# A change to a kernel

A Trainium2 kernel in raw Bass. Each change is traced through the code before it is run; then its result is given, and at the end why.

## The inputs

The reference program's inputs, by name, type and shape:

~~~text
x: float32 [128, 64, 128]
ctx_1024: float32 [128, 64, 128]
mask_BxSxS2_ik1: int32 [128, 64, 64]
L0_attn_Wqkv_w: float32 [384, 128]
L0_attn_Wqkv_b: float32 [384]
L0_attn_out_w: float32 [128, 128]
L0_attn_out_b: float32 [128]
L0_attn_distance_decay: float32 [1]
L0_xattn_Wq: float32 [128, 128]
L0_xattn_bq: float32 [128]
L0_xattn_Wk: float32 [32, 128]
L0_xattn_bk: float32 [32]
L0_xattn_Wv: float32 [32, 128]
L0_xattn_bv: float32 [32]
L0_xattn_Wo: float32 [128, 128]
L0_xattn_bo: float32 [128]
L0_xattn_ln_g: float32 [128]
L0_xattn_ln_b: float32 [128]
L0_ffn_router_w: float32 [8, 128]
L0_ffn_router_b: float32 [8]
L0_ffn_W: float32 [8, 128, 256]
L0_ffn_V: float32 [8, 128, 256]
L0_ffn_W_out: float32 [8, 256, 128]
L1_attn_Wq: float32 [128, 1024]
L1_attn_Wk: float32 [128, 1024]
L1_attn_Wv: float32 [128, 1024]
L1_attn_Wo: float32 [1024, 128]
L1_attn_bo: float32 [128]
L1_xattn_w_cq: float32 [128]
L1_xattn_b_cq: float32 []
L1_xattn_w_c: float32 [128]
L1_xattn_b_c: float32 []
L1_xattn_w_q: float32 [128]
L1_xattn_b_q: float32 []
L1_xattn_W_l: float32 [128, 512]
L1_xattn_b_l: float32 [128]
L1_ffn_wr: float32 [128, 8]
L1_ffn_br: float32 [8]
L1_ffn_w1: float32 [8, 128, 512]
L1_ffn_b1: float32 [8, 512]
L1_ffn_w2: float32 [8, 512, 128]
L1_ffn_b2: float32 [8, 128]
~~~

## The kernel

This version passes the check below. Parts that the changes do not touch are left out, as marked.

~~~python
from contextlib import ExitStack, contextmanager
import numpy as np
import concourse.bass as bass
from concourse import mybir
F32 = mybir.dt.float32
BF16 = mybir.dt.bfloat16
I32 = mybir.dt.int32
U32 = mybir.dt.uint32
ALU = mybir.AluOpType
ACT = mybir.ActivationFunctionType
AX = mybir.AxisListType
P = 128
SEQ = 64
LN_EPS = 1e-5
RSQRT_BITS = float(0x5F3759DF)
NEG = -1e30
H0, D0 = 16, 8
GRP = 4
# ... lines 19 to 21 left out
PAIRS = 8
UNROLL = 4
GROUP = 4
PEEL = 8
class Kept:
    def __init__(self, tiles):
        self.tiles = tiles
# ... lines 29 to 42 left out
def pipeline(eng, tiles, step, lag, unroll=UNROLL, peel=PEEL):
    body = (tiles - peel) // unroll
    for i in range(peel):
        step(i, i % unroll)
    with eng.Fori(0, body) as j:
        for u in range(unroll):
            step(j * unroll + (peel + u), u)
    for i in range(peel + body * unroll, tiles + lag):
        step(i, i % unroll)
def late(t, n):
    return not isinstance(t, int) or t >= n
def has(t, tiles):
    return not isinstance(t, int) or 0 <= t < tiles
def bc(ap, axis, n):
    return ap.unsqueeze(axis).to_broadcast([*ap.shape[:axis], n, *ap.shape[axis:]])
def keep_with_stats(dve, row, kept, st, mv, kept_mv, t, st_ready, mv_ready, mv_kept):
    dve.bn_stats(st, row).then_inc(st_ready, 1)
    dve.wait_ge(st_ready, t + 1)
    dve.tensor_scalar(kept, row, 1.0, None, ALU.mult)
    dve.bn_aggr(mv, st).then_inc(mv_ready, 1)
    dve.wait_ge(mv_ready, t + 1)
    dve.tensor_scalar(kept_mv, mv, 1.0, None, ALU.mult).then_inc(mv_kept, 1)
# ... lines 65 to 68 left out
class LoadedStats:
    def __init__(self, dve, k, st, sems, half, loaded):
        self.dve, self.k, self.st, self.loaded = dve, k, st, loaded
        self.st_ready, self.mv_ready, self.newton = sems
        self.count = k.tiles // GROUP // 2
        self.first = half * self.count
    def step(self, n):
        dve, k = self.dve, self.k
        if n < self.count:
# ... lines 78 to 82 left out
            op.then_inc(self.st_ready, 1)
        if n:
            dve.wait_ge(self.st_ready, n)
            for m in range(GROUP):
                op = dve.bn_aggr(k.mean_var[:, (self.first + n - 1) * GROUP + m], self.st[:, (n - 1) % 2, m])
            op.then_inc(self.mv_ready, 1)
        if n == self.count:
            tiles = slice(self.first * GROUP, (self.first + self.count) * GROUP)
            dve.wait_ge(self.mv_ready, self.count)
# ... lines 92 to 98 left out
class GroupStats:
    def __init__(self, dve, tiles, row, all_stats, st, mv, st_ready, mv_ready, mv_kept):
        self.dve, self.groups, self.row, self.all_stats, self.st, self.mv = dve, tiles // GROUP, row, all_stats, st, mv
        self.st_ready, self.mv_ready, self.mv_kept = st_ready, mv_ready, mv_kept
    def by_row(self, g, v):
        for n in range(GROUP):
            op = self.dve.bn_stats(self.st[:, v, n], self.row[:, v, n])
        op.then_inc(self.st_ready, 1)
    def keep_and_aggregate(self, made, v):
        kept = made - 1
        if has(made, self.groups):
            self.dve.wait_ge(self.st_ready, made + 1)
            if late(made, 2):
                self.dve.wait_ge(self.mv_kept, made - 1)
        if has(kept, self.groups):
            self.dve.wait_ge(self.mv_ready, kept + 1)
            self.dve.tensor_scalar(self.all_stats[:, group(kept)], self.mv[:, 1 - v], 1.0, None, ALU.mult)\
                .then_inc(self.mv_kept, 1)
        if has(made, self.groups):
            for n in range(GROUP):
                op = self.dve.bn_aggr(self.mv[:, v, n], self.st[:, v, n])
            op.then_inc(self.mv_ready, 1)
def layer_norm_scales(dve, k, mean_var, scale, shift, newton):
    tiles = mean_var.shape[1]
    ve, square = k.ln_var[:, 0:tiles], k.ln_square[:, 0:tiles]
    count = [0]
    def op(instruction):
        count[0] += 1
        instruction.then_inc(newton, 1)
        dve.wait_ge(newton, count[0])
    op(dve.tensor_scalar(ve, mean_var[:, :, 1], LN_EPS, None, ALU.add))
    op(dve.tensor_scalar(scale.bitcast(I32), ve.bitcast(I32), -0.5, RSQRT_BITS, ALU.mult, ALU.add))
    for _ in range(3):
        op(dve.tensor_tensor(square, scale, scale, ALU.mult))
# ... lines 133 to 140 stand in the diff
    with ExitStack() as c:
        def sb(n, shape, dt=F32):
            return c.enter_context(nc.sbuf_tensor(f"{name}_{n}", shape, dt))
        def ps(n, shape):
            return c.enter_context(nc.psum_tensor(f"{name}_{n}", shape, F32))
        new_sem = c.enter_context(stage_semaphores(nc))
        def sem(n):
# ... lines 148 to 158 stand in the diff
        rec = sb("rec", [P, 2, H0])
        o_sb = sb("o", [P, 2, H0, D0])
# ... lines 161 to 207 stand in the diff
        def _(sp):
            if not cross:
                sp.dma_start(k.mask_in[:], k.in_mask.rearrange("n p s -> p n s")).then_inc(mask_loaded, 16)
                issue_loads(sp, k.later_loads, later_loaded)
                sp.wait_ge(later_loaded, 16 * len(k.later_loads))
# ... lines 213 to 219 stand in the diff
        def _(pool):
            pool.memset(vbd[:], 0.0).then_inc(setup, 1)
            pool.wait_ge(setup, 1)
            pool.memset(vbd[0:SEQ, :, :, :, 0, D0:D0 + 1], 1.0)
# ... lines 224 to 302 stand in the diff
                                       start=True, stop=True)
                mm.then_inc(o_made, 1)
            def o_transpose(t, v):
                pe.wait_ge(o_ready, t + 1)
                if late(t, 1):
                    pe.wait_ge(x_added, t)
                pe.transpose(ot_ps, o_sb[:, v % 2].rearrange("p h d -> p (h d)"), k.ident[:]).then_inc(ot_made, 1)
            def out_project(t, v):
# ... lines 311 to 422 stand in the diff
        def sb(n, shape, dt=F32):
            return c.enter_context(nc.sbuf_tensor(f"xp_{n}", shape, dt))
        new_sem = c.enter_context(stage_semaphores(nc))
        def sem(n):
            return new_sem(f"xp_{n}")
        ROWS = [P, 2, GROUP, P]
        on, ot, xb, row = sb("on", ROWS), sb("ot", ROWS), sb("xb", ROWS), sb("row", ROWS)
        st = sb("st", [P, 2, GROUP, 6])
        mv = sb("mv", [P, 2, GROUP, 2])
# ... lines 432 to 434 left out
        on_ready, ot_made, ot_ready, y_made = sem("on_ready"), sem("ot_made"), sem("ot_ready"), sem("y_made")
        newton = sem("newton")
        xb_ready, x_added, row_kept = sem("xb_ready"), sem("x_added"), sem("row_kept")
        stored = [sem(f"stored{n}") for n in range(2)]
        st_ready, mv_ready, mv_kept = sem("st_ready"), sem("mv_ready"), sem("mv_kept")
# ... lines 440 to 442 left out
        def _(pool):
            pool.memset(zero_row[:], 0.0).then_inc(zeroed, 1)
            def step(g, u):
                if late(g, 2):
                    pool.wait_ge(x_added, g - 1)
                pool.tensor_tensor(xb[:, u], k.x_res[:, group(g)], bc(k.x_bo[:], 1, GROUP), ALU.add).then_inc(xb_ready, 1)
            group_pipeline(pool, NT, step, 0)
        @block.tensor
        def _(pe):
            def step(i, u):
                if has(i, NT // GROUP):
                    pe.wait_ge(on_ready, i + 1)
                    if late(i, 2):
                        pe.wait_ge(ot_ready, i - 1)
                    for n in range(GROUP):
                        mm = pe.transpose(ps_t[u][:, n], on[:, u, n], k.ident[:])
                    mm.then_inc(ot_made, 1)
                g, v = i - 1, 1 - u
                if has(g, NT // GROUP):
                    pe.wait_ge(ot_ready, g + 1)
                    if late(g, 2):
                        pe.wait_ge(x_added, g - 1)
                    for n in range(GROUP):
                        mm = pe.matmul(ps_y[v][:, n], ot[:, v, n], k.x_wo[:], start=True, stop=True)
                    mm.then_inc(y_made, 1)
            group_pipeline(pe, NT, step, 1)
        @block.scalar
        def _(act):
            def step(i, u):
                if has(i, NT // GROUP):
                    act.wait_ge(ot_made, i + 1)
# ... lines 474 to 521 left out
def set_up(nc, k):
    NT = k.tiles
    with ExitStack() as c:
        new_sem = c.enter_context(stage_semaphores(nc))
        def sem(n):
            return new_sem(f"su_{n}")
# ... lines 528 to 531 left out
        st = c.enter_context(nc.sbuf_tensor("su_st", [P, 2, GROUP, 6], F32))
        loaded, dd_loaded = sem("loaded"), sem("dd_loaded")
        newton = sem("newton")
        dd_ready, dec, st_ready, mv_ready = sem("dd_ready"), sem("dec"), sem("st_ready"), sem("mv_ready")
# ... lines 536 to 559 left out
def router(nc, k, name, weight, bias, xn_dram, x_copy_dram):
    NT = k.tiles
    NG = NT // GROUP
    with ExitStack() as c:
        def sb(n, shape, dt=F32):
            return c.enter_context(nc.sbuf_tensor(f"{name}_{n}", shape, dt))
        new_sem = c.enter_context(stage_semaphores(nc))
        def sem(n):
            return new_sem(f"{name}_{n}")
        BUFS = 4
        xn = sb("xn", [P, BUFS, GROUP, P])
        xt = sb("xt", [P, BUFS, GROUP, P])
# ... lines 572 to 575 left out
        xn_ready, xt_made, xt_ready = sem("xn_ready"), sem("xt_made"), sem("xt_ready")
# ... lines 577 to 650 left out
def chosen_slots(nc, k, name, top, slots, w_slot):
    NT = k.tiles
    NS = slots
    with ExitStack() as c:
        def sb(n, shape, dt=F32):
            return c.enter_context(nc.sbuf_tensor(f"{name}_{n}", shape, dt))
        new_sem = c.enter_context(stage_semaphores(nc))
        def sem(n):
            return new_sem(f"{name}_{n}")
# ... lines 660 to 662 left out
        first = sb("first", [P, NT])
# ... lines 664 to 674 left out
        part = sb("part", [P, 2, top, NT])
        zeros = sb("zeros", [P, NT])
# ... lines 677 to 695 left out
        done = sem("done")
# ... lines 697 to 731 left out
            def op(instruction):
                count[0] += 1
                instruction.then_inc(done, 1)
                dve.wait_ge(done, count[0])
# ... lines 736 to 823 left out
    NT = k.tiles
    with ExitStack() as c:
        def sb(n, shape, dt=F32):
            return c.enter_context(nc.sbuf_tensor(f"m0_{n}", shape, dt))
        new_sem = c.enter_context(stage_semaphores(nc))
        def sem(n):
            return new_sem(f"m0_{n}")
# ... lines 831 to 836 left out
        st = sb("st", [P, 2, GROUP, 6])
# ... lines 838 to 841 left out
        xt_made, xt_ready, h_made, gate_ready = sem("xt_made"), sem("xt_ready"), sem("h_made"), sem("gate_ready")
        hid_ready, y_made, y_ready = sem("hid_ready"), sem("y_made"), sem("y_ready")
        newton = sem("newton")
        st_ready, mv_ready = sem("st_ready"), sem("mv_ready")
# ... lines 846 to 938 left out
def wide_head_attention(nc, k):
    NT = k.tiles
    HALF = D1 // 2
    scale = float(D1) ** -0.5
    with ExitStack() as c:
        def sb(n, shape, dt=F32):
            return c.enter_context(nc.sbuf_tensor(f"wa_{n}", shape, dt))
        def ps(n, shape):
            return c.enter_context(nc.psum_tensor(f"wa_{n}", shape, F32))
        new_sem = c.enter_context(stage_semaphores(nc))
        def sem(n):
            return new_sem(f"wa_{n}")
        xn = sb("xn", [P, 2, P])
        xt = sb("xt", [P, 2, P])
        rot = [sb(f"rot{n}", [P, H1, 2, HALF]) for n in range(2)]
        cross = [sb(f"cross{n}", [P, H1, 2, HALF]) for n in range(2)]
        qt = sb("qt", [P, 2, PAIRS, P])
        kbd = sb("kbd", [P, 2, PAIRS, 2, P])
        vbd = sb("vbd", [P, 4, 2, PAIRS, 2, D1])
        sd = sb("sd", [P, 4, H1, SEQ])
        mx = sb("mx", [P, 4, H1])
        total = sb("total", [P, 2, H1])
        rec = sb("rec", [P, 2, H1])
        pt = sb("pt", [P, 2, PAIRS, P])
        o_sb = sb("o", [P, 2, H1, D1])
        ot = sb("ot", [P, 2, PAIRS, P])
        xb = sb("xb", [P, 2, P])
        row = sb("row", [P, 2, P])
        st = sb("st", [P, 2, 6])
        rest_st = sb("rest_st", [P, 2, GROUP, 6])
        mv = sb("mv", [P, 2, 2])
        ps_p = ps("ps_p", [P, 2, 512])
        ps_t = ps("ps_t", [P, PAIRS, P])
        ps_s = ps("ps_s", [P, H1, SEQ])
        ps_o = ps("ps_o", [P, 2, 512])
        newton = sem("newton")
        rest_sums, rest_ready, rest_newton = sem("rest_sums"), sem("rest_ready"), sem("rest_newton")
        setup = sem("setup")
        xn_ready, xt_made, xt_ready = sem("xn_ready"), sem("xt_made"), sem("xt_ready")
        qk_made = [sem("q_made"), sem("k_made")]
# ... lines 979 to 982 left out
        v_made, v_ready = sem("v_made"), sem("v_ready")
        s_made, mx_ready, s_taken, p_ready = sem("s_made"), sem("mx_ready"), sem("s_taken"), sem("p_ready")
        sub_ready = sem("sub_ready")
        total_ready, rec_ready = sem("total_ready"), sem("rec_ready")
        pt_made, pt_ready = sem("pt_made"), sem("pt_ready")
        o_made, o_ready, ot_made, ot_ready = sem("o_made"), sem("o_ready"), sem("ot_made"), sem("ot_ready")
        y_made, xb_ready, x_added = sem("y_made"), sem("xb_ready"), sem("x_added")
        st_ready, mv_ready, mv_kept = sem("st_ready"), sem("mv_ready"), sem("mv_kept")
        TURNS = [("o", 4, ot_ready), ("q", 1, qk_t_ready[0]), ("p", 3, pt_ready),
# ... lines 992 to 1008 left out
                def stage(t, v):
                    pool.wait_ge(crossed[n], t + 1)
                    pool.tensor_tensor(rot[n][:], rot[n][:], cross[n][:], ALU.add).then_inc(rotated[n], 1)
# ... lines 1012 to 1031 left out
                def stage(i, t, v):
                    if n == 0:
                        pe.wait_ge(xt_ready, t + 1)
                        if late(t, 1):
                            pe.wait_ge(v_ready, t)
                    else:
                        pe.wait_ge(crossed[0], t + 1)
                    weight = (k.l1_wq, k.l1_wk)[n]
                    for half in range(2):
                        mm = pe.matmul(ps_p[:, half], xt[:, v % 2], weight[:, half * 512:(half + 1) * 512],
                                       start=True, stop=True)
                    mm.then_inc(qk_made[n], 1)
# ... lines 1044 to 1052 left out
                def stage(i, t, v):
                    pe.wait_ge(rotated[n], t + 1)
                    wait_for_turn(pe, "qk"[n], i)
                    flat = rot[n][:].rearrange("p (n h) s d -> p n (h s d)", h=2)
                    for m in range(PAIRS):
                        mm = pe.transpose(ps_t[:, m], flat[:, m], k.ident[:])
                    mm.then_inc(qk_t_made[n], 1)
# ... lines 1060 to 1157 left out
            def normalise(t, v):
                if late(t, 2):
                    dve.wait_ge(xt_made, t - 1)
                dve.tensor_scalar(xn[:, v % 2], k.x_res[:, t], k.ln_scale[:, bass.ds(t, 1)], k.ln_shift[:, bass.ds(t, 1)],
                                  ALU.mult, ALU.add).then_inc(xn_ready, 1)
            def rotate(n):
                def stage(t, v):
                    dve.wait_ge(qk_made[n], t + 1)
                    if late(t, 1):
                        dve.wait_ge(qk_t_made[n], t)
                    src = ps_p[:].rearrange("p b (h s d) -> p (b h) s d", s=2, d=HALF)
                    dve.tensor_tensor(rot[n][:].rearrange("p h s d -> p (h s) d"), src.rearrange("p h s d -> p (h s) d"),
                                      bc(k.cos[:], 1, 2 * H1), ALU.mult)
                    dve.tensor_tensor(cross[n][:, :, 0], src[:, :, 1], bc(k.neg_sin[:], 1, H1), ALU.mult)
                    dve.tensor_tensor(cross[n][:, :, 1], src[:, :, 0], bc(k.sin[:], 1, H1), ALU.mult)\
                        .then_inc(crossed[n], 1)
# ... lines 1174 to 1219 left out
def context_scores(nc, k):
    NT = k.tiles
    NG = NT // GROUP
    with ExitStack() as c:
        def sb(n, shape, dt=F32):
            return c.enter_context(nc.sbuf_tensor(f"cs_{n}", shape, dt))
        new_sem = c.enter_context(stage_semaphores(nc))
        def sem(n):
            return new_sem(f"cs_{n}")
        ROWS = [P, 2, GROUP, P]
        xn, prod, att, e = sb("xn", ROWS), sb("prod", ROWS), sb("att", ROWS), sb("e", ROWS)
        cs = sb("cs", ROWS)
        ctx_t = sb("ctx_t", ROWS)
        COLUMN = [P, 2, GROUP]
        own = sb("own", COLUMN)
        neg_mx, total, rec = sb("neg_mx", COLUMN), sb("total", COLUMN), sb("rec", COLUMN)
        ps_x = [c.enter_context(nc.psum_tensor(f"cs_x{n}", [P, GROUP, P], F32)) for n in range(2)]
        ps_s = [c.enter_context(nc.psum_tensor(f"cs_s{n}", [P, GROUP, P], F32)) for n in range(2)]
        ps_a = [c.enter_context(nc.psum_tensor(f"cs_a{n}", [P, GROUP, P], F32)) for n in range(2)]
        ctx_loaded = [sem(f"ctx_loaded{n}") for n in range(2)]
        xn_ready, prod_ready, own_ready, xt_made = sem("xn_ready"), sem("prod_ready"), sem("own_ready"), sem("xt_made")
        cs_ready, s_made, mx_ready, e_ready = sem("cs_ready"), sem("s_made"), sem("mx_ready"), sem("e_ready")
        rec_ready, att_ready, at_made, at_ready = sem("rec_ready"), sem("att_ready"), sem("at_made"), sem("at_ready")
# ... lines 1243 to 1352 left out
def token_weights(nc, k):
    NT = k.tiles
    with ExitStack() as c:
        def sb(n, shape):
            return c.enter_context(nc.sbuf_tensor(f"tw_{n}", shape, F32))
        new_sem = c.enter_context(stage_semaphores(nc))
        def sem(n):
            return new_sem(f"tw_{n}")
        e = sb("e", [NT, 2, SEQ])
        mx = sb("mx", [NT, 2])
        rec = sb("rec", [NT, 2])
        ps_m = c.enter_context(nc.psum_tensor("tw_m", [P, 512], F32))
        ps_w = c.enter_context(nc.psum_tensor("tw_w", [P, 512], F32))
        m_made, sub_ready, e_ready, w_ready, w_made, op_done = (sem(n) for n in ("m_made", "sub_ready", "e_ready", "w_ready",
                                                                              "w_made", "op_done"))
# ... lines 1368 to 1393 left out
def context_mix(nc, k):
    NT = k.tiles
    NG = NT // GROUP
    with ExitStack() as c:
        def sb(n, shape, dt=F32):
            return c.enter_context(nc.sbuf_tensor(f"cm_{n}", shape, dt))
        new_sem = c.enter_context(stage_semaphores(nc))
        def sem(n):
            return new_sem(f"cm_{n}")
        ROWS = [P, 2, GROUP, P]
        ctx, xn, xb, row = sb("ctx", ROWS), sb("xn", ROWS), sb("xb", ROWS), sb("row", ROWS)
        wb = sb("wb", ROWS)
        feat = sb("feat", [P, 2, 4, GROUP, P])
        st = sb("st", [P, 2, GROUP, 6])
        mv = sb("mv", [P, 2, GROUP, 2])
        ps_x, ps_c, ps_q, ps_z = ([c.enter_context(nc.psum_tensor(f"cm_{q}{n}", [P, GROUP, P], F32)) for n in range(2)]
                                  for q in "xcqz")
        ctx_loaded = [sem(f"ctx_loaded{n}") for n in range(2)]
        xn_ready, wb_ready, xt_made, c_ready = sem("xn_ready"), sem("wb_ready"), sem("xt_made"), sem("c_ready")
        c2q_made, c2q_ready, q2c_made = sem("c2q_made"), sem("c2q_ready"), sem("q2c_made")
        c_c2q_ready, c_q2c_ready, z_made = sem("c_c2q_ready"), sem("c_q2c_ready"), sem("z_made")
        newton = sem("newton")
        xb_ready, x_added, row_kept = sem("xb_ready"), sem("x_added"), sem("row_kept")
        st_ready, mv_ready, mv_kept = sem("st_ready"), sem("mv_ready"), sem("mv_kept")
# ... lines 1418 to 1522 left out
def one_expert_ffn(nc, k, out_rows):
    NT = k.tiles
    NS = NT + NE - 1
    FF = 4
    with ExitStack() as c:
        def sb(n, shape, dt=F32):
            return c.enter_context(nc.sbuf_tensor(f"m1_{n}", shape, dt))
        new_sem = c.enter_context(stage_semaphores(nc))
        def sem(n):
            return new_sem(f"m1_{n}")
# ... lines 1533 to 1538 left out
        xt = sb("xt", [P, 2, P])
        hid = sb("hid", [P, 2, FF, P])
        xb = sb("xb", [P, 4, P])
# ... lines 1542 to 1550 left out
        from_ready, wt_ready, xt_made, xt_ready = (sem(n) for n in ("from_ready", "wt_ready", "xt_made", "xt_ready"))
        h_made, hid_ready, y_made, xb_ready, y_ready = (sem(n) for n in ("h_made", "hid_ready", "y_made", "xb_ready",
# ... lines 1553 to 1631 left out
        def _(dve):
            def step(i, u):
                t, v = i - 2, (u - 2) % 4
                if has(t, NS):
                    if late(t, 4):
                        dve.wait_ge(y_ready, t - 3)
                        dve.wait_ge(hid_ready, t - 3)
                        dve.wait_ge(y_made, t - 3)
# ... lines 1640 to 1643 left out
                    dve.tensor_tensor(xb[:, v], xg[:, v, 0:P], b2[:, v], ALU.add).then_inc(xb_ready, 1)
                t, v = i - 4, u
                if has(t, NS):
                    dve.wait_ge(xb_ready, t + 1)
                    if late(t, 4):
                        dve.wait_ge(scattered[v], 4 * (t - v))
                    dve.wait_ge(y_made, t + 1)
                    dve.tensor_scalar(to_row[:, v], k.scatter_idx[:, bass.ds(t, 1)], 1.0, None, ALU.mult)
                    dve.tensor_tensor(y[:, v], ps_y[v % 2][:, 0:P], xb[:, v], ALU.add).then_inc(y_ready, 1)
            pipeline(dve, NS, step, 4)
def issue_loads(queue, loads, loaded):
    for tile, src in loads:
        queue.dma_start(tile, src).then_inc(loaded, 16)
def build(nc, a):
    NT = a["x"].shape[0]
    k = Kept(NT)
    with ExitStack() as outer:
# ... lines 1661 to 1667 left out
        def res(n, shape, dt=F32, src=None, stack=outer, loads=None):
# ... lines 1669 to 1672 left out
        def rows(n):
# ... lines 1674 to 1682 left out
        def first(n, shape, dt=F32, src=None):
            return res(n, shape, dt, src, outer, k.first_loads)
        def later(n, shape, dt=F32, src=None):
            return res(n, shape, dt, src, outer, k.later_loads)
        k.x_res = first("x_res", [P, NT, P])
        k.mean_var = first("mean_var", [P, NT, 2])
        k.ln_scale = first("ln_scale", [P, NT])
# ... lines 1690 to 1695 stand in the diff
        slots = NT + NE - 1
        k.logits = later("logits", [P, NT, NE])
        k.iota_e = later("iota_e", [P, NE], src=a["iota"][:, 0:NE].to_broadcast([P, NE]))
        k.iota_cap = later("iota_cap", [P, NE], src=a["iota_cap"].to_broadcast([P, NE]))
# ... lines 1700 to 1703 left out
        k.before = later("before", [P, P], BF16, src=a["before"])
# ... lines 1705 to 1725 left out
        for n, part in enumerate(("l1_b_cq", "l1_b_c", "l1_b_q")):
# ... lines 1727 to 1731 left out
        with ExitStack() as moe0:
# ... lines 1733 to 1735 left out
            k.f0_v = m0("f0_v", [P, NE, 2 * P], src=a["f0_v"])
            k.f0_out = m0("f0_out", [P, NE, 2, P], src=a["f0_out"])
            k.w_slot = m0("w_slot", [P, NE * CAP // P])
            with ExitStack() as layer0:
# ... lines 1740 to 1748 stand in the diff
                k.x_bo = r0("x_bo_rows", [P, P], src=rows("x_bo"))
                k.x_bv_rows = r0("x_bv_rows", [P, P], src=rows("x_bv"))
                k.decay = r0("decay", [P, SEQ])
                k.mask_all = r0("mask_all", [P, NT, SEQ], BF16)
# ... lines 1753 to 1784 left out
def _layout(v):
    c, f, bf = np.ascontiguousarray, np.float32, mybir.dt.np(BF16)
    B = v["x"].shape[0]
    NT = B * SEQ // P
    i, s = np.arange(P), np.arange(SEQ)
    same = (i // SEQ)[:, None] == (i // SEQ)[None]
    o = {}
    o["dist"] = np.abs((i % SEQ)[:, None] - s[None]).astype(f)
    o["ident"] = np.eye(P, dtype=f)
# ... lines 1794 to 1800 stand in the diff
    o["empty_id"] = (P + NT * P + i[:, None] + P * np.arange(NT + NE)[None]).astype(f)
    o["before"] = (i[:, None] < i[None]).astype(bf)
    o["ones_bf"] = np.ones((P, P), bf)
    o["same_seq"] = same.astype(f)
# ... lines 1805 to 1817 left out
    o["a_wo"], o["a_bo"] = v["L0_attn_out_w"].T, v["L0_attn_out_b"].reshape(1, P)
    def repeated(w):
        return np.repeat(w.reshape(H0 // GRP, 1, D0, -1), GRP, axis=1).reshape(P, -1)
    o["x_wq"], o["x_bq"] = v["L0_xattn_Wq"].T, v["L0_xattn_bq"].reshape(P, 1)
# ... lines 1822 to 1827 stand in the diff
    o["f0_out"] = v["L0_ffn_W_out"].reshape(NE, 2, P, P).transpose(2, 0, 1, 3)
    halves = np.concatenate([np.arange(0, D1, 2), np.arange(1, D1, 2)])
    for q in "qk":
        o["l1_w" + q] = v["L1_attn_W" + q].reshape(P, H1, D1)[:, :, halves].reshape(P, H1 * D1)
# ... lines 1832 to 1858 left out
    NT = a["x"].shape[0]
# ... lines 1860 to 1866 left out
~~~

## The check

Each version is built for the chip and then run in the instruction-level simulator with its race detector on. The run must end, and the outputs must be finite and agree with the reference within bounds. A version can fail by a data race, a semaphore race, a deadlock, NaN or inf, wrong values, a read of memory that it has not written, or a refusal by the build. The simulator fills memory that was never written with NaN and refuses most reads of bytes that still belong to an earlier tile.

## Change 1, to the kernel above

~~~diff
--- before.py
+++ after.py
@@ -133,8 +133,25 @@
         op(dve.scalar_tensor_tensor(out=square, in0=square, scalar=-0.5, in1=ve, op0=ALU.mult, op1=ALU.mult))
         op(dve.scalar_tensor_tensor(out=scale, in0=square, scalar=1.5, in1=scale, op0=ALU.add, op1=ALU.mult))
     op(dve.scalar_tensor_tensor(out=shift, in0=mean_var[:, :, 0], scalar=-1.0, in1=scale, op0=ALU.mult, op1=ALU.mult))
+def scales_from_halves(dve, k, halves, mean_var, scale, shift, done, newton):
+    tiles = halves.shape[1]
+    part = k.ln_part[:, :, 0:tiles]
+    count = [0]
+    def op(instruction):
+        count[0] += 1
+        instruction.then_inc(done, 1)
+        dve.wait_ge(done, count[0])
+    op(dve.tensor_tensor(part[:, 0], halves[:, :, 1], halves[:, :, 4], ALU.subtract))
+    op(dve.tensor_tensor(part[:, 1], halves[:, :, 1], halves[:, :, 4], ALU.add))
+    op(dve.tensor_tensor(part[:, 2], halves[:, :, 2], halves[:, :, 5], ALU.add))
+    op(dve.scalar_tensor_tensor(out=part[:, 3], in0=part[:, 0], scalar=0.25, in1=part[:, 0], op0=ALU.mult, op1=ALU.mult))
+    op(dve.scalar_tensor_tensor(out=mean_var[:, :, 1], in0=part[:, 2], scalar=1.0 / P, in1=part[:, 3],
+                                op0=ALU.mult, op1=ALU.add))
+    op(dve.tensor_scalar(mean_var[:, :, 0], part[:, 1], 0.5, None, ALU.mult))
+    layer_norm_scales(dve, k, mean_var, scale, shift, newton)
 def small_head_attention(nc, k, name, cross):
     NT = k.tiles
+    SLOTS = 8
     scale = float(1.0 / np.sqrt(D0))
     wq, wk, wv, bq, bk, bv = ((k.x_wq, k.x_wk, k.x_wv, k.x_bq, k.x_bk, k.x_bv_rows) if cross else
                               (k.a_wq, k.a_wk, k.a_wv, k.a_bq, k.a_bk, k.a_bv))
@@ -148,11 +165,10 @@
             return new_sem(f"{name}_{n}")
         xn = sb("xn", [P, 2, P])
         xt = sb("xt", [P, 2, P])
-        q_sb = sb("q", [P, 2, P])
         k_sb = sb("k", [P, 2, P])
-        qm = sb("qm", [P, 2, GRP, P])
+        qm = sb("qm", [P, 2, 2, P])
         km = sb("km", [P, 2, GRP, P])
-        vbd = sb("vbd", [P, 4, 2, PAIRS, 2, D0 + 1])
+        vbd = sb("vbd", [P, SLOTS, 2, PAIRS, 2, D0 + 1])
         sd = sb("sd", [P, 4, H0, SEQ])
         mx = sb("mx", [P, 4, H0])
         pt = sb("pt", [P, 2, PAIRS, P])
@@ -161,47 +177,31 @@
         ctx_t = sb("ctx_t", [P, 4, P]) if cross else None
         ot_sb = sb("ot", [P, 2, P])
         xb = sb("xb", [P, 2, P])
-        row = sb("row", [P, 2, P])
-        st = sb("st", [P, 2, 6])
+        halves = sb("halves", [P, NT, 6])
         rest_st = sb("rest_st", [P, 2, GROUP, 6])
-        mv = sb("mv", [P, 2, 2])
-        ps_xt = ps("ps_xt", [P, 512])
-        ps_qkv = ps("ps_qkv", [P, 4, P])
+        ps_xq = ps("ps_xq", [P, 4, P])
+        ps_kv = ps("ps_kv", [P, 4, P])
         ps_s = ps("ps_s", [P, H0, SEQ])
         ps_pt = ps("ps_pt", [P, PAIRS, P])
         ps_o = ps("ps_o", [P, 512])
         ps_y = ps("ps_y", [P, 512])
         o_ps = ps_o[:, 0:H0 * (D0 + 1)].rearrange("p (h d) -> p h d", d=D0 + 1)
         ot_ps, y_ps = ps_y[:, 0:P], ps_y[:, P:2 * P]
-        newton = sem("newton")
+        newton, from_halves = sem("newton"), sem("from_halves")
         rest_sums, rest_ready, rest_newton = sem("rest_sums"), sem("rest_ready"), sem("rest_newton")
         setup = sem("setup")
         mask_loaded, later_loaded = sem("mask_loaded"), sem("later_loaded")
         ctx_loaded = [sem(f"ctx_loaded{n}") for n in range(4)]
-        xn_ready = sem("xn_ready")
-        xt_made = sem("xt_made")
-        xt_ready = sem("xt_ready")
-        qkv_made = sem("qkv_made")
-        qkv_ready = sem("qkv_ready")
-        masked = sem("masked")
-        s_made = sem("s_made")
-        s_taken = sem("s_taken")
-        mx_ready = sem("mx_ready")
-        sub_ready = sem("sub_ready")
-        p_ready = sem("p_ready")
-        pt_made = sem("pt_made")
-        pt_ready = sem("pt_ready")
-        o_made = sem("o_made")
-        rec_ready = sem("rec_ready")
-        o_ready = sem("o_ready")
-        ot_made = sem("ot_made")
-        ot_ready = sem("ot_ready")
-        y_made = sem("y_made")
-        xb_ready = sem("xb_ready")
-        x_added = sem("x_added")
-        st_ready = sem("st_ready")
-        mv_ready = sem("mv_ready")
-        mv_kept = sem("mv_kept")
+        xn_ready, xt_made, xt_ready = sem("xn_ready"), sem("xt_made"), sem("xt_ready")
+        q_made, q_ready = sem("q_made"), sem("q_ready")
+        kv_made, k_ready, v_ready, km_ready = sem("kv_made"), sem("k_ready"), sem("v_ready"), sem("km_ready")
+        s_made, s_taken, mx_ready = sem("s_made"), sem("s_taken"), sem("mx_ready")
+        sub_ready, p_ready = sem("sub_ready"), sem("p_ready")
+        pt_made, pt_ready = sem("pt_made"), sem("pt_ready")
+        o_made, rec_ready, o_ready = sem("o_made"), sem("rec_ready"), sem("o_ready")
+        ot_made, ot_ready, y_made = sem("ot_made"), sem("ot_ready"), sem("y_made")
+        xb_ready, x_added, o_kept, summed = sem("xb_ready"), sem("x_added"), sem("o_kept"), sem("summed")
+        LAST = 9 if cross else 11
         nc.scalar.preload_act_table(ACT.Exp)
         block = c.enter_context(nc.Block())
         @block.sync
@@ -213,7 +213,7 @@
                 return
             def load_ctx(t, u):
                 if late(t, 4):
-                    sp.wait_ge(qkv_made, t - 3)
+                    sp.wait_ge(kv_made, t - 3)
                 sp.dma_start(ctx_t[:, u, :], k.in_ctx_t[t]).then_inc(ctx_loaded[u], 16)
             pipeline(sp, NT, load_ctx, 0)
         @block.gpsimd
@@ -224,79 +224,77 @@
             pool.memset(vbd[SEQ:P, :, :, :, 1, D0:D0 + 1], 1.0).then_inc(setup, 1)
             def subtract_max(t, v):
                 pool.wait_ge(mx_ready, t + 1)
-                pool.tensor_tensor(sd[:, v], sd[:, v], mx[:, v].unsqueeze(2).to_broadcast([P, H0, SEQ]),
+                pool.tensor_tensor(sd[:, v % 4], sd[:, v % 4], mx[:, v % 4].unsqueeze(2).to_broadcast([P, H0, SEQ]),
                                    ALU.subtract).then_inc(sub_ready, 1)
             def split_heads(t, v):
-                pool.wait_ge(qkv_ready, t + 1)
+                pool.wait_ge(k_ready, t + 1)
                 if late(t, 2):
                     pool.wait_ge(s_made, t - 1)
                 pool.tensor_tensor(km[:, v % 2], bc(k_sb[:, v % 2], 1, GRP), k.head_mask[:].to_broadcast([P, GRP, P]),
-                                   ALU.mult)
-                pool.tensor_tensor(qm[:, v % 2], bc(q_sb[:, v % 2], 1, GRP), k.group_mask[:].to_broadcast([P, GRP, P]),
-                                   ALU.mult).then_inc(masked, 1)
+                                   ALU.mult).then_inc(km_ready, 1)
             def add_bias(t, v):
                 if cross:
                     pool.wait_ge(o_ready, t + 1)
-                    if late(t, 2):
-                        pool.wait_ge(mv_kept, t - 1)
-                    pool.tensor_tensor(row[:, v % 2], o_sb[:, v % 2].rearrange("p h d -> p (h d)"), bv[:],
-                                       ALU.add).then_inc(xb_ready, 1)
+                    pool.tensor_tensor(k.o_all[:, t], o_sb[:, v % 2].rearrange("p h d -> p (h d)"), bv[:],
+                                       ALU.add).then_inc(o_kept, 1)
                 else:
                     if late(t, 2):
                         pool.wait_ge(x_added, t - 1)
                     pool.tensor_tensor(xb[:, v % 2], k.x_res[:, t], k.a_bo[:], ALU.add).then_inc(xb_ready, 1)
             def step(i, u):
-                for stage, behind in ((subtract_max, 4), (split_heads, 2), (add_bias, 6)):
+                for stage, behind in ((subtract_max, 5), (split_heads, 3), (add_bias, 9)):
                     if has(i - behind, NT):
-                        stage(i - behind, (u - behind) % UNROLL)
-            pipeline(pool, NT, step, 6, UNROLL, 3 * UNROLL)
+                        stage(i - behind, (u - behind) % SLOTS)
+            pipeline(pool, NT, step, LAST, SLOTS, 2 * SLOTS)
         @block.tensor
         def _(pe):
             pe.wait_ge(setup, 2)
             def x_transpose(t, v):
                 pe.wait_ge(xn_ready, t + 1)
                 if late(t, 1):
-                    pe.wait_ge(xt_ready, t)
-                pe.transpose(ps_xt[:, 0:P], xn[:, v % 2], k.ident[:]).then_inc(xt_made, 1)
+                    pe.wait_ge(q_ready, t)
+                pe.transpose(ps_xq[:, 0], xn[:, v % 2], k.ident[:]).then_inc(xt_made, 1)
             def project(t, v):
                 pe.wait_ge(xt_ready, t + 1)
+                pe.matmul(ps_xq[:, 1], wq[:], xt[:, v % 2], start=True, stop=True).then_inc(q_made, 1)
                 if late(t, 1):
-                    pe.wait_ge(qkv_ready, t)
+                    pe.wait_ge(v_ready, t)
                 if cross:
-                    pe.wait_ge(ctx_loaded[v], 16 + 4 * (t - v))
-                kv = ctx_t[:, v] if cross else xt[:, v % 2]
-                pe.matmul(ps_qkv[:, 0], wq[:], xt[:, v % 2], start=True, stop=True)
-                pe.matmul(ps_qkv[:, 1], wk[:], kv, start=True, stop=True)
+                    pe.wait_ge(ctx_loaded[v % 4], 16 + 4 * (t - v % 4))
+                kv = ctx_t[:, v % 4] if cross else xt[:, v % 2]
+                pe.matmul(ps_kv[:, 0], wk[:], kv, start=True, stop=True)
                 for b in range(2):
                     for half in range(2):
-                        mm = pe.matmul(ps_qkv[half * SEQ:(half + 1) * SEQ, 2 + b], kv[:, b * SEQ:(b + 1) * SEQ],
-                                       wv[:], start=True, stop=True)
-                mm.then_inc(qkv_made, 1)
+                        mm = pe.matmul(ps_kv[half * SEQ:(half + 1) * SEQ, 1 + b], kv[:, b * SEQ:(b + 1) * SEQ],
+                                       wv[:, half], start=True, stop=True)
+                mm.then_inc(kv_made, 1)
             def scores(t, v):
-                pe.wait_ge(masked, t + 1)
+                pe.wait_ge(q_ready, t + 1)
+                pe.wait_ge(km_ready, t + 1)
                 if late(t, 1):
                     pe.wait_ge(s_taken, t)
-                for g in range(GRP):
-                    for b in range(2):
-                        rows = slice(b * SEQ, (b + 1) * SEQ)
-                        mm = pe.matmul(ps_s[rows, GRP * g:GRP * g + GRP], qm[:, v % 2, g, rows],
-                                       km[:, v % 2, :, rows], start=True, stop=True)
+                for odd in range(2):
+                    for pair in range(2):
+                        g, of = 2 * pair + odd, slice(pair * SEQ, (pair + 1) * SEQ)
+                        for b in range(2):
+                            rows = slice(b * SEQ, (b + 1) * SEQ)
+                            mm = pe.matmul(ps_s[rows, GRP * g:GRP * g + GRP], qm[of, v % 2, odd, rows],
+                                           km[of, v % 2, :, rows], start=True, stop=True)
                 mm.then_inc(s_made, 1)
             def p_transpose(t, v):
                 pe.wait_ge(p_ready, t + 1)
                 if late(t, 1):
-                    pe.wait_ge(pt_ready, 2 * t)
-                flat = sd[:, v].rearrange("p (n h) s -> p n (h s)", h=2)
+                    pe.wait_ge(pt_ready, t)
+                flat = sd[:, v % 4].rearrange("p (n h) s -> p n (h s)", h=2)
                 for n in range(PAIRS):
                     mm = pe.transpose(ps_pt[:, n], flat[:, n], k.ident[:])
                 mm.then_inc(pt_made, 1)
             def values(t, v):
-                pe.wait_ge(pt_ready, 2 * t + 1)
+                pe.wait_ge(pt_ready, t + 1)
+                pe.wait_ge(v_ready, t + 1)
                 if late(t, 1):
                     pe.wait_ge(o_ready, t)
                 for n in range(PAIRS):
-                    if n == PAIRS // 2:
-                        pe.wait_ge(pt_ready, 2 * t + 2)
                     for b in range(2):
                         rows = slice(b * SEQ, (b + 1) * SEQ)
                         mm = pe.matmul(o_ps[rows, 2 * n:2 * n + 2], pt[:, v % 2, n, rows], vbd[:, v, b, n],
@@ -311,112 +309,117 @@
                 pe.wait_ge(ot_ready, t + 1)
                 pe.matmul(y_ps, ot_sb[:, v % 2], k.a_wo[:], start=True, stop=True).then_inc(y_made, 1)
             def step(i, u):
-                for stage, behind in ((x_transpose, 1), (o_transpose, 7), (p_transpose, 6), (project, 2),
-                                      (out_project, 7), (values, 6), (scores, 3)):
+                for stage, behind in ((scores, 4), (x_transpose, 1), (o_transpose, 9), (p_transpose, 7), (project, 2),
+                                      (out_project, 10), (values, 8)):
                     if cross and stage in (o_transpose, out_project):
                         continue
                     if has(i - behind, NT):
-                        stage(i - behind, (u - behind) % UNROLL)
-            pipeline(pe, NT, step, 7, UNROLL, 3 * UNROLL)
+                        stage(i - behind, (u - behind) % SLOTS)
+            pipeline(pe, NT, step, LAST, SLOTS, 2 * SLOTS)
         @block.scalar
         def _(act):
             act.wait_ge(setup, 2)
+            def normalise(t, v):
+                if late(t, 2):
+                    act.wait_ge(xt_made, t - 1)
+                act.activation(xn[:, v % 2], k.x_res[:, t], ACT.Identity, scale=k.ln_scale[:, bass.ds(t, 1)],
+                               bias=k.ln_shift[:, bass.ds(t, 1)]).then_inc(xn_ready, 1)
             def x_copy(t, v):
                 act.wait_ge(xt_made, t + 1)
                 if late(t, 2):
-                    act.wait_ge(qkv_made, t - 1)
-                act.copy(xt[:, v % 2], ps_xt[:, 0:P]).then_inc(xt_ready, 1)
-            def qkv_copy(t, v):
-                act.wait_ge(qkv_made, t + 1)
+                    act.wait_ge(kv_made, t - 1)
+                act.copy(xt[:, v % 2], ps_xq[:, 0]).then_inc(xt_ready, 1)
+            def kv_copy(t, v):
+                act.wait_ge(kv_made, t + 1)
                 if late(t, 2):
-                    act.wait_ge(masked, t - 1)
-                act.activation(k_sb[:, v % 2], ps_qkv[:, 1], ACT.Identity, bias=bk[:])
-                act.activation(q_sb[:, v % 2], ps_qkv[:, 0], ACT.Identity, bias=bq[:])
-                if late(t, 4):
-                    act.wait_ge(o_made, t - 3)
-                for half in range(2):
-                    rows = slice(half * SEQ, (half + 1) * SEQ)
-                    src = ps_qkv[rows, 2:4].rearrange("p b (n h d) -> p b n h d", h=2, d=D0)
-                    op = act.copy(vbd[rows, v, :, :, half, 0:D0], src[:, :, :, half])
-                op.then_inc(qkv_ready, 1)
+                    act.wait_ge(km_ready, t - 1)
+                act.activation(k_sb[:, v % 2], ps_kv[:, 0], ACT.Identity, bias=bk[:]).then_inc(k_ready, 1)
+                if late(t, SLOTS):
+                    act.wait_ge(o_made, t - SLOTS + 1)
+                act.copy(vbd[:, v, :, :, :, 0:D0], ps_kv[:, 1:3].rearrange("p b (n h d) -> p b n h d", h=2, d=D0))\
+                   .then_inc(v_ready, 1)
             def exponential(t, v):
                 act.wait_ge(sub_ready, t + 1)
-                act.activation(sd[:, v], sd[:, v], ACT.Exp, scale=scale).then_inc(p_ready, 1)
+                act.activation(sd[:, v % 4], sd[:, v % 4], ACT.Exp, scale=scale).then_inc(p_ready, 1)
             def p_copy(t, v):
                 act.wait_ge(pt_made, t + 1)
                 if late(t, 2):
                     act.wait_ge(o_made, t - 1)
-                for half in range(2):
-                    pairs = slice(half * PAIRS // 2, (half + 1) * PAIRS // 2)
-                    act.copy(pt[:, v % 2, pairs], ps_pt[:, pairs]).then_inc(pt_ready, 1)
+                act.copy(pt[:, v % 2], ps_pt[:]).then_inc(pt_ready, 1)
             def o_copy(t, v):
                 act.wait_ge(ot_made, t + 1)
                 if late(t, 2):
                     act.wait_ge(y_made, t - 1)
                 act.activation(ot_sb[:, v % 2], ot_ps, ACT.Identity, bias=bv[:]).then_inc(ot_ready, 1)
             def step(i, u):
-                for stage, behind in ((x_copy, 1), (o_copy, 7), (p_copy, 6), (qkv_copy, 2), (exponential, 4)):
+                for stage, behind in ((x_copy, 1), (o_copy, 9), (exponential, 6), (kv_copy, 2), (p_copy, 7),
+                                      (normalise, 0)):
                     if cross and stage is o_copy:
                         continue
                     if has(i - behind, NT):
-                        stage(i - behind, (u - behind) % UNROLL)
-            pipeline(act, NT, step, 7, UNROLL, 3 * UNROLL)
+                        stage(i - behind, (u - behind) % SLOTS)
+                if not cross and isinstance(i, int) and i == 12:
+                    act.wait_ge(rest_newton, 12)
+            pipeline(act, NT, step, LAST, SLOTS, 2 * SLOTS)
         @block.vector
         def _(dve):
             norm = ((k.o_mean_var, k.o_scale[:], k.o_shift[:]) if cross else
                     (k.mean_var, k.ln_scale[:], k.ln_shift[:]))
-            def normalise(t, v):
-                if late(t, 2):
-                    dve.wait_ge(xt_made, t - 1)
-                dve.tensor_scalar(xn[:, v % 2], k.x_res[:, t], k.ln_scale[:, bass.ds(t, 1)], k.ln_shift[:, bass.ds(t, 1)],
-                                  ALU.mult, ALU.add).then_inc(xn_ready, 1)
             def softmax(t, v):
                 dve.wait_ge(s_made, t + 1)
                 if late(t, 4):
                     dve.wait_ge(pt_made, t - 3)
                 if cross:
-                    dve.scalar_tensor_tensor(out=sd[:, v], in0=bc(k.mask_all[:, t], 1, H0), scalar=NEG, in1=ps_s[:],
+                    dve.scalar_tensor_tensor(out=sd[:, v % 4], in0=bc(k.mask_all[:, t], 1, H0), scalar=NEG, in1=ps_s[:],
                                              op0=ALU.mult, op1=ALU.add).then_inc(s_taken, 1)
                 else:
-                    dve.tensor_tensor(sd[:, v], ps_s[:], bc(k.decay[:], 1, H0), ALU.mult).then_inc(s_taken, 1)
+                    dve.tensor_tensor(sd[:, v % 4], ps_s[:], bc(k.decay[:], 1, H0), ALU.mult).then_inc(s_taken, 1)
                 dve.wait_ge(s_taken, t + 1)
-                dve.tensor_reduce(mx[:, v], sd[:, v], AX.X, ALU.max).then_inc(mx_ready, 1)
+                dve.tensor_reduce(mx[:, v % 4], sd[:, v % 4], AX.X, ALU.max).then_inc(mx_ready, 1)
+            def split_groups(t, v):
+                dve.wait_ge(q_made, t + 1)
+                if late(t, 2):
+                    dve.wait_ge(s_made, t - 1)
+                dve.scalar_tensor_tensor(out=qm[:, v % 2], in0=bc(ps_xq[:, 1], 1, 2), scalar=bq[:],
+                                         in1=k.pair_mask[:].to_broadcast([P, 2, P]), op0=ALU.add, op1=ALU.mult)\
+                   .then_inc(q_ready, 1)
             def divide(t, v):
                 dve.wait_ge(o_made, t + 1)
+                dve.reciprocal(rec[:, v % 2], o_ps[:, :, D0]).then_inc(rec_ready, 1)
                 if late(t, 2):
-                    dve.wait_ge(xb_ready if cross else ot_made, t - 1)
-                dve.reciprocal(rec[:, v % 2], o_ps[:, :, D0]).then_inc(rec_ready, 1)
+                    dve.wait_ge(o_kept if cross else ot_made, t - 1)
                 dve.wait_ge(rec_ready, t + 1)
                 dve.tensor_tensor(o_sb[:, v % 2], o_ps[:, :, 0:D0], rec[:, v % 2].unsqueeze(2).to_broadcast([P, H0, D0]),
                                   ALU.mult).then_inc(o_ready, 1)
             def residual(t, v):
-                all_rows, all_stats = (k.o_all, k.o_mean_var) if cross else (k.x_res, k.mean_var)
-                dve.wait_ge(xb_ready, t + 1)
-                if late(t, 2):
-                    dve.wait_ge(mv_kept, t - 1)
+                if cross:
+                    dve.wait_ge(o_kept, t + 1)
+                else:
+                    dve.wait_ge(xb_ready, t + 1)
+                    dve.wait_ge(y_made, t + 1)
+                    dve.tensor_tensor(k.x_res[:, t], y_ps, xb[:, v % 2], ALU.add).then_inc(x_added, 1)
+            def sums(t, v):
                 if not cross:
-                    dve.wait_ge(y_made, t + 1)
-                    dve.tensor_tensor(row[:, v % 2], y_ps, xb[:, v % 2], ALU.add).then_inc(x_added, 1)
                     dve.wait_ge(x_added, t + 1)
-                keep_with_stats(dve, row[:, v % 2], all_rows[:, t], st[:, v % 2], mv[:, v % 2], all_stats[:, t], t,
-                                st_ready, mv_ready, mv_kept)
+                dve.bn_stats(halves[:, t], (k.o_all if cross else k.x_res)[:, t]).then_inc(summed, 1)
             def make_mask(t, v):
-                if not late(t, 1):
+                if not late(t, 4):
                     dve.wait_ge(mask_loaded, 16)
-                dve.scalar_tensor_tensor(out=k.mask_all[:, t], in0=k.mask_in[:, t], scalar=0.0, in1=k.future[:],
-                                         op0=ALU.is_equal, op1=ALU.max)
+                dve.scalar_tensor_tensor(out=k.mask_all[:, bass.ds(t - 3, 4)], in0=k.mask_in[:, bass.ds(t - 3, 4)],
+                                         scalar=0.0, in1=bc(k.future[:], 1, 4), op0=ALU.is_equal, op1=ALU.max)
             rest = LoadedStats(dve, k, rest_st, (rest_sums, rest_ready, rest_newton), 1, 16)
             def step(i, u):
-                for stage, behind in ((softmax, 4), (residual, 7), (divide, 6), (normalise, 0), (make_mask, 7)):
-                    if cross and stage is make_mask:
-                        continue
+                for stage, behind in ((softmax, 4), (residual, LAST - 1), (split_groups, 2), (sums, LAST - 1),
+                                      (divide, 8)):
                     if has(i - behind, NT):
-                        stage(i - behind, (u - behind) % UNROLL)
+                        stage(i - behind, (u - behind) % SLOTS)
+                if not cross and u % 4 == 3 and has(i, NT):
+                    make_mask(i, u)
                 if not cross and isinstance(i, int) and 3 <= i <= 3 + rest.count:
                     rest.step(i - 3)
-            pipeline(dve, NT, step, 7, UNROLL, 3 * UNROLL)
-            dve.wait_ge(mv_kept, NT)
-            layer_norm_scales(dve, k, *norm, newton)
+            pipeline(dve, NT, step, LAST, SLOTS, 2 * SLOTS)
+            dve.wait_ge(summed, NT)
+            scales_from_halves(dve, k, halves[:], *norm, from_halves, newton)
 def project_cross(nc, k):
     NT = k.tiles
     with ExitStack() as c:
@@ -1690,6 +1693,7 @@
         k.ln_shift = first("ln_shift", [P, NT])
         k.ln_var = first("ln_var", [P, NT])
         k.ln_square = first("ln_square", [P, NT])
+        k.ln_part = first("ln_part", [P, 4, NT])
         k.ident = first("ident", [P, P], src=a["ident"])
         k.neg_ident = first("neg_ident", [P, P], BF16, src=a["neg_ident"])
         k.future = first("future", [P, SEQ], BF16, src=a["future"])
@@ -1740,9 +1744,10 @@
                 def r0(n, shape, dt=F32, src=None):
                     return res(n, shape, dt, src, layer0, k.first_loads)
                 k.head_mask = r0("head_mask", [P, GRP, 1], src=a["head_mask"])
-                k.group_mask = r0("group_mask", [P, GRP, 1], src=a["group_mask"])
-                k.a_wq, k.a_wk, k.a_wv, k.a_wo, k.x_wq, k.x_wk, k.x_wv, k.x_wo = (
-                    r0(n, [P, P], src=a[n]) for n in ("a_wq", "a_wk", "a_wv", "a_wo", "x_wq", "x_wk", "x_wv", "x_wo"))
+                k.pair_mask = r0("pair_mask", [P, 2, 1], src=a["pair_mask"])
+                k.a_wq, k.a_wk, k.a_wo, k.x_wq, k.x_wk, k.x_wo = (
+                    r0(n, [P, P], src=a[n]) for n in ("a_wq", "a_wk", "a_wo", "x_wq", "x_wk", "x_wo"))
+                k.a_wv, k.x_wv = (r0(n, [P, 2, P], src=a[n]) for n in ("a_wv", "x_wv"))
                 k.a_bq, k.a_bk, k.a_bv, k.x_bq, k.x_bk, k.x_ln_g, k.x_ln_b = (
                     r0(n, [P, 1], src=a[n]) for n in ("a_bq", "a_bk", "a_bv", "x_bq", "x_bk", "x_ln_g", "x_ln_b"))
                 k.a_bo = r0("a_bo_rows", [P, P], src=rows("a_bo"))
@@ -1794,7 +1799,7 @@
     o["neg_ident"] = (NEG * np.eye(P)).astype(bf)
     o["future"] = (s[None] > (i % SEQ)[:, None]).astype(bf)
     o["head_mask"] = ((i // D0) % GRP == np.arange(GRP)[:, None]).T.astype(f)[:, :, None]
-    o["group_mask"] = (i // (GRP * D0) == np.arange(GRP)[:, None]).T.astype(f)[:, :, None]
+    o["pair_mask"] = ((i // (GRP * D0)) % 2 == np.arange(2)[:, None]).T.astype(f)[:, :, None]
     o["iota"] = np.arange(256, dtype=f).reshape(1, 256)
     o["iota_cap"] = (CAP * np.arange(NE) + 1).astype(f).reshape(1, NE)
     o["place"] = i.astype(f).reshape(P, 1)
@@ -1822,6 +1827,11 @@
     o["x_wk"], o["x_bk"] = repeated(v["L0_xattn_Wk"]).T, repeated(v["L0_xattn_bk"])
     o["x_wv"], o["x_bv"] = repeated(v["L0_xattn_Wv"]).T, repeated(v["L0_xattn_bv"]).reshape(1, P)
     o["x_wo"], o["x_bo"] = v["L0_xattn_Wo"].T, v["L0_xattn_bo"].reshape(1, P)
+    for n in ("a_wv", "x_wv"):
+        by_half = np.zeros((P, 2, H0 // 2, 2, D0), f)
+        for half in range(2):
+            by_half[:, half, :, half] = o[n].reshape(P, H0 // 2, 2, D0)[:, :, half]
+        o[n] = by_half.reshape(P, 2, P)
     o["x_ln_g"], o["x_ln_b"] = v["L0_xattn_ln_g"].reshape(P, 1), v["L0_xattn_ln_b"].reshape(P, 1)
     o["f0_rw"], o["f0_rb"] = v["L0_ffn_router_w"].T, v["L0_ffn_router_b"].reshape(1, NE)
     o["f0_w"], o["f0_v"] = v["L0_ffn_W"].transpose(1, 0, 2), v["L0_ffn_V"].transpose(1, 0, 2)
~~~

### Trace

1. The diff in order.
 - New `scales_from_halves`: reads `halves`; writes `k.ln_part`, `mean_var`; increments `from_halves`.
 - `SLOTS = 8`; `qm` shrinks, `vbd` grows to 8 slots; `row`, `st`, `mv`, `q_sb` go; `halves` is new.
 - `ps_xt`/`ps_qkv` become `ps_xq`/`ps_kv`; semaphores are split; `LAST = 9 if cross else 11`.
 - Sync: `ctx_t` reuse waits on `kv_made`.
 - Pool: only `km` is masked; `add_bias` writes `k.o_all` in cross; distances 5, 3, 9.
 - PE: `q` and `kv` apart, half-height scores, new order and distances.
 - ACT: takes `normalise`, one `vbd` copy, one `pt` copy, a `rest_newton` wait at i == 12.
 - DVE: `split_groups`, direct `x_res` write, `sums`, masks four at a time.
 - Build and layout: `ln_part`, `pair_mask`, split `a_wv`/`x_wv`.

2. `scales_from_halves`. With even/odd halves at fields 1, 2 and 4, 5, the variance is (M2 sum)/P + 0.25·diff², and the mean half the sum. This fits if fields 2 and 5 are count times variance; the Trainium skill does not say. Each op waits on `done` before the next. `ln_part` gets all four rows from this function before their reads.

3. Space. PSUM: `ps_xq` 1 bank, `ps_kv` 1, `ps_s` 16·64·4 = 4 KiB = 2, `ps_pt` 2, `ps_o` 1, `ps_y` 1: 8 banks, exactly what exists. SBUF: `vbd` +4608 bytes, split weights +1024, `qm` −2048, `q` −1024, `row` −1024, plus about 40 bytes per tile; the total cannot be formed from the printed lines.

4. Bank `ps_xq`: can PE write column block 0 for tile t while DVE reads block 1 of t−1? `x_transpose` waits `q_ready` ≥ t, which `split_groups(t-1)` gives at its end. `project(t)` waits `xt_ready` ≥ t+1, so ACT's read of block 0 is over. `ps_kv` is guarded by `v_ready` ≥ t, on the later of ACT's two reads; the Trainium skill states ScalarE's queue is strict FIFO. Closed.

5. Scores. Row half `pair` 0 gives g = 0, 1, heads 0–7, bank 0 of `ps_s`; pair 1 gives g = 2, 3, heads 8–15, bank 1. The Trainium skill's PSUM page forbids two row tiles in one bank at once; here each row tile keeps its own bank. `pair_mask` keeps (i // 32) % 2 == odd, so 32 rows of the 64 survive, and `km` separates the four heads. The sums are right.

6. Value slots. `vbd` reuse at t ≥ 8 waits `o_made` ≥ t−7, so tile t−8 was consumed. The full copy writes zeros for the other half, from the zero-padded `wv`, and leaves the ones column D0 alone. `sd` reuse waits `pt_made` ≥ t−3, tile t−4 transposed. `pt` waits `o_made` ≥ t−1. These hold.

7. ACT at i == 12 waits `rest_newton` ≥ 12. `layer_norm_scales` has 2 + 3·3 + 1 = 12 ops. The wait falls in the peel of 16 steps. DVE issues its last `rest.step` at i = 3 + count, which for 64 tiles is 11; the tile count itself is not printed. No cycle comes from this wait at that size.

8. PE order in self attention. The tuple is `(scores, 4), (x_transpose, 1), (o_transpose, 9), (p_transpose, 7), (project, 2), (out_project, 10), (values, 8)`. The unchanged body of `o_transpose` has `if late(t, 1): pe.wait_ge(x_added, t)`. Who raises `x_added` to t? `residual(t-1)` on DVE, which first does `dve.wait_ge(y_made, t + 1)` for its own tile. Who raises `y_made`? `out_project(t-1)` on PE.
 - i = 8: `values(0)` issues, raising `o_made` to 1.
 - i = 9: `o_transpose(0)`, no `x_added` wait; `ot_made` becomes 1. `out_project` has i − 10 = −1, so it is skipped.
 - i = 10: `scores(6)`, `x_transpose(9)`, then `o_transpose(1)`, t = 1, late: wait `x_added` ≥ 1.
 - `x_added` is 0. Its first increment is `residual(0)` at DVE i = 10 (LAST − 1 = 10), which waits `y_made` ≥ 1.
 - `y_made` first rises in `out_project(0)`, at PE i = 10, listed after `o_transpose`.
 So PE stands at `o_transpose(1)` and its own `out_project(0)` is behind it in program order.

9. Can anything free it? Is there another increment of `x_added`? Only `residual` has it. Another of `y_made`? Only `out_project`. Does PE reorder past the wait? The Trainium skill gives PE only the pull-ahead of weight loads; matmuls stay in program order. In the earlier version both stages stood at distance 7, so `out_project(0)` at i = 7 preceded `o_transpose(1)` at i = 8. The new distance of 10 against 9 turns that around. The cycle is PE → DVE → PE, with no schedule that avoids it.

10. Cross attention, DVE. LAST is 9, so `residual` stands at 8, before `(divide, 8)` in the same tuple. At i = 8 `residual(0)` waits `o_kept` ≥ 1; `add_bias(0)` on Pool waits `o_ready` ≥ 1; that comes from `divide(0)`, later in the same DVE step. A second cycle of the same kind, in the other use of this function.

11. Before i = 10 in self: does anything fail sooner? DVE's mask at i = 3 covers tiles 0–3 after `mask_loaded`; i = 7 covers 4–7. `divide(0)` at i = 8 needs only `o_made`. `normalise` on ACT reads `ln_scale` for the first half, filled outside the changed code. Tests of reads and banks up to there close in steps 4 to 6. The 4-free-dimension `vbd` copy fits the four pairs of an operand.

12. Weighing. The cycle at PE i = 10 is certain and falls in the first peel; step 10's would stop the cross call even without it. The mean/variance field meaning and the space total stay open but less likely. The forecast is that the run hangs, with PE waiting for `x_added` and DVE for `y_made`.

Verdict before the run: it deadlocks (chance of passing: 2 in 100).

### Result

The version deadlocked.

~~~text
DeadlockException: Deadlock detected!
simulate(): machine quiescent with 47 timeline(s) still parked — deadlock:
  core 0 I-1920: parked on SemWait { wait: SyncWait { sync_type: semaphore, id: 169, ant_name: Some("sa_xt_made"), wait_mode: sem_ge_imm, wait_value: Some(2), wait_reg: None }, receive_overhead_ns: 8 }
  core 0 I-2474: parked on SemWait { wait: SyncWait { sync_type: semaphore, id: 171, ant_name: Some("sa_q_made"), wait_mode: sem_ge_imm, wait_value: Some(1), wait_reg: None }, receive_overhead_ns: 7 }
[cut]
~~~

## Trying a fix

The cut message shows waits for `sa_xt_made` at 2 and `sa_q_made` at 1. `x_transpose(1)` at PE i = 2 waits `q_ready` ≥ 1 from `split_groups(0)`, which waits `q_made` ≥ 1. `project(0)` gives that, but stands behind `x_transpose` in the same step. The new `q_ready` wait set it off; step 4 checked only its safety. `project` must come first. `residual(i-10)` precedes `split_groups(i-2)` on DVE, so `out_project` must also precede `x_transpose`. With the distances 10 and 9 kept, it must precede `o_transpose` for step 8's cycle too. Step 10's cycle needs cross `residual` one step after `divide`. Reordering keeps the bank guard, which dropping the wait would lose. With `LAST` 9 or 10, `residual` and `sums` can stand at `LAST`.

~~~diff
--- before.py
+++ after.py
@@ -202,5 +202,5 @@
         ot_made, ot_ready, y_made = sem("ot_made"), sem("ot_ready"), sem("y_made")
         xb_ready, x_added, o_kept, summed = sem("xb_ready"), sem("x_added"), sem("o_kept"), sem("summed")
-        LAST = 9 if cross else 11
+        LAST = 9 if cross else 10
         nc.scalar.preload_act_table(ACT.Exp)
         block = c.enter_context(nc.Block())
@@ -310,6 +310,6 @@
                 pe.matmul(y_ps, ot_sb[:, v % 2], k.a_wo[:], start=True, stop=True).then_inc(y_made, 1)
             def step(i, u):
-                for stage, behind in ((scores, 4), (x_transpose, 1), (o_transpose, 9), (p_transpose, 7), (project, 2),
-                                      (out_project, 10), (values, 8)):
+                for stage, behind in ((scores, 4), (project, 2), (out_project, 10), (o_transpose, 9), (p_transpose, 7),
+                                      (x_transpose, 1), (values, 8)):
                     if cross and stage in (o_transpose, out_project):
                         continue
@@ -410,5 +410,5 @@
             rest = LoadedStats(dve, k, rest_st, (rest_sums, rest_ready, rest_newton), 1, 16)
             def step(i, u):
-                for stage, behind in ((softmax, 4), (residual, LAST - 1), (split_groups, 2), (sums, LAST - 1),
+                for stage, behind in ((softmax, 4), (residual, LAST), (split_groups, 2), (sums, LAST),
                                       (divide, 8)):
                     if has(i - behind, NT):
~~~

Every wait now points to an earlier pipeline step, or to a stage of the same step that its producer reaches without the waiter. `project(i-2)` and `out_project(i-10)` need only ACT's step i − 1; cross `residual(i-9)` needs Pool's step i, which needs DVE's step i − 1. The largest distances, 10 and 9, equal `LAST`, so every tile drains. The statistics fields and left-out users of the changed weights remain unproved, and the deadlock may have hidden a fault there. Chance of passing: 77 in 100.

The patched version passed the check.

The run confirms the three changed places together, none tested alone; the patched version was not run on a chip. It cures the deadlock and gives up issuing `x_transpose` ahead of `p_transpose` and `o_transpose`. "must also precede `x_transpose`" holds only with DVE's order and distances kept. "needs cross `residual` one step after `divide`": standing after `divide` in that step, with `sums` after it, would end that cycle too. "need only ACT's step": cross `project` also waits for `ctx_loaded`.

## Why change 1 failed

The rule comes from the code: a wait must not need an increment that stands later on the same engine. In the passing kernel `x_transpose` also stood before `project`, but its `pe.wait_ge(xt_ready, t)` needed only ACT's copy, made one step before. A chip would hang too: the Trainium skill lets PE pull ahead only weight loads, and it lists unsatisfiable waits as a cause of hangs.

The trace in hindsight. Right outcome by a wrong first cause. Step 4 decided it: it ended "Closed." on `q_ready` for bank order. It named `split_groups(t-1)` as the stage that raises it, but did not follow that stage's own wait back to PE. Step 8's "i = 8: `values(0)` issues" is false, and so are its lines for i = 9 and i = 10 and its "PE stands at `o_transpose(1)`" as events of this run: PE stops at i = 2. Step 11's "Tests of reads and banks up to there close" missed that. Step 12's "PE waiting for `x_added` and DVE for `y_made`" is false: by the printed order PE waits for `q_ready`, and by the message DVE waits for `q_made`.

The later cycles of steps 8 and 10 stand in the code; the failing run reached neither. The patched version has neither: it puts `out_project` before `o_transpose`, and cross `residual` at distance 9, after `divide` at 8. Step 3's unformed space total was no obstacle, since the build let the version through to the simulator. Step 2's field meaning was not tested by the failing run, but the patched version keeps those lines and its values agree with the reference.

To carry over. When a wait in a software pipeline moves to another semaphore, or stages change order or distance, follow each affected wait back, through the waits that stand before its increment on the other engines, to the waiting engine's own program order, starting at the first trip where the wait is active (here t = 1, i = 2).
